# A change to a kernel

A Trainium2 kernel in Tile for eight cores. Each change is traced through the code before it is run; then its result is given, and at the end why.

## The inputs

From the reference program:

~~~python
kernel_name = 'mk_decoder_preln_d1_seqx_r8_ae37d6'
~~~

The reference program's inputs, by name, type and shape, before any split over the cores:

~~~text
x: bfloat16 [32, 64, 512]
ctx_4096: bfloat16 [32, 64, 512]
L0_attn_qkv_w: bfloat16 [12288, 512]
L0_attn_out_w: bfloat16 [512, 4096]
L0_attn_gate_w: bfloat16 [4096, 512]
L0_attn_norm_w: bfloat16 [4096]
L0_xattn_Wq: bfloat16 [64, 64]
L0_xattn_bq: bfloat16 [64]
L0_xattn_Wk: bfloat16 [64, 64]
L0_xattn_bk: bfloat16 [64]
L0_xattn_Wv: bfloat16 [64, 64]
L0_xattn_bv: bfloat16 [64]
L0_ffn_identity: bfloat16 [512, 512]
~~~

## The kernel

This version passes the check below.

~~~python
from contextlib import ExitStack
import ml_dtypes
import numpy as np
import concourse.bass as bass
import concourse.tile as tile
from concourse import mybir
BF = mybir.dt.bfloat16
F32 = mybir.dt.float32
ALU = mybir.AluOpType
ACT = mybir.ActivationFunctionType
AX = mybir.AxisListType
GROUPS = [list(range(8))]
ALL = ("core_a", "core_b", "hbm")
NJ = 4
NH = 4
def input_shard_spec():
    return {
        "L0_attn_qkv_w": (ALL, None),
        "L0_attn_gate_w": (ALL, None),
        "L0_attn_out_w": (None, ALL),
        "L0_attn_norm_w": (ALL,),
    }
def _constants():
    heads, layer, n_layers = 32, 1, 32
    base = 1.0 / 2.0 ** (8.0 / heads)
    factor = 1.0 - layer / (n_layers - 1 + 1e-5) + 1e-5
    slope = base ** (np.arange(heads) + 1.0) * factor
    p = np.arange(128)
    same = (p[:, None] // 64) == (p[None, :] // 64)
    diff = p[None, :] - p[:, None]
    keep = same & (diff >= 0)
    mask = np.where(keep[None], np.exp(-slope[:, None, None] * np.maximum(diff, 0)[None]), 0.0)
    mask = mask.reshape(8, NH, 128, 128).transpose(0, 2, 1, 3).reshape(8, 128, NH * 128)
    ident = np.eye(128)
    sel = np.zeros((128, 4, 128))
    for t in range(4):
        for c in range(16):
            sel[c::16, t, 4 * c + t] = 1.0
            sel[c::16, t, 64 + 4 * c + t] = 1.0
    twice = np.zeros((128, 128))
    twice[:64] = np.concatenate([np.eye(64), np.eye(64)], axis=1)
    common = np.concatenate([ident, sel.reshape(128, 512), twice], axis=1)
    return mask.astype(ml_dtypes.bfloat16), common.astype(ml_dtypes.bfloat16)
def kernel(tc, ins, outs):
    nc = tc.nc
    mask_np, common_np = _constants()
    mask_d = nc.inline_tensor(mask_np, name="decay_mask")
    common_d = nc.inline_tensor(common_np, name="ident_sel")
    x, ctx = ins["x"], ins["ctx_4096"]
    qkvw, gw, ow = ins["L0_attn_qkv_w"], ins["L0_attn_gate_w"], ins["L0_attn_out_w"]
    with ExitStack() as es:
        P = es.enter_context(tc.sbuf_pool(name="const", bufs=1))
        W = es.enter_context(tc.sbuf_pool(name="work", bufs=3))
        S = es.enter_context(tc.sbuf_pool(name="small", bufs=4))
        PS = es.enter_context(tc.psum_pool(name="psum", bufs=2))
        es.enter_context(nc.allow_non_contiguous_dma(reason="small parameter vectors"))
        ET = mybir.EngineType
        es.enter_context(tc.manual_schedule(engines={ET.PE, ET.Activation, ET.DVE, ET.SP}))
        common = P.tile([128, 768], BF, name="common")
        ident = common[:, 0:128]
        sel = common[:, 128:640].rearrange("p (t c) -> p t c", t=4)
        twice = common[:, 640:768]
        ctxs = P.tile([128, 4, 512], BF, name="ctxs")
        wqk = P.tile([128, 3, 128], BF, name="wqk")
        bqk = P.tile([128, 3], BF, name="bqk")
        uf = P.tile([128, 1], F32, name="uf")
        bvf = P.tile([128, 1], F32, name="bvf")
        xs = [P.tile([128, 4, 512], BF, name=f"xs{j}") for j in range(NJ)]
        xT = [P.tile([128, 4, 4, 128], BF, name=f"xT{j}") for j in range(NJ)]
        wqkT = P.tile([128, 4, 4, 256], BF, name="wqkT")
        wvT = P.tile([128, 4, 512], BF, name="wvT")
        gT = P.tile([128, 4, 512], BF, name="gT")
        oT = P.tile([128, 4, 512], BF, name="oT")
        STP = [P.tile([128, 4, 128], BF, name=f"oS{i}") for i in range(NH)]
        iT = P.tile([128, 4, 4, 128], BF, name="iT")
        idn = xs[0]
        nw = P.tile([128, 4], BF, name="nw")
        nwf = P.tile([128, 4], F32, name="nwf")
        mask = P.tile([128, 4, 128], BF, name="mask")
        xres = P.tile([128, 3, 512], BF, name="xres")
        ones = P.tile([128, 128], BF, name="ones")
        mhalf = P.tile([128, 4], F32, name="mhalf")
        epst = P.tile([128, 1], F32, name="epst")
        amat = P.tile([128, 128], BF, name="amat")
        wvp = P.tile([128, 128], BF, name="wvp")
        wvH = P.tile([128, 2, 128], BF, name="wvH")
        wvD = P.tile([128, 128], BF, name="wvD")
        PT = [P.tile([128, 4, 4, 128], BF, name=f"PT{j}") for j in range(NJ)]
        xresb = P.tile([128, 512], F32, name="xresb")
        recv01 = P.tile([128, 514], BF, name="recv01")
        recv2 = P.tile([128, 514], BF, name="recv2")
        recv3 = P.tile([128, 2056], BF, name="recv3")
        gath01 = P.tile([128, 8, 512], BF, name="gath01")
        gath2 = P.tile([64, 8, 512], BF, name="gath2")
        gath3 = [P.tile([64, 8, 256], BF, name=f"gath3{h}") for h in range(2)]
        res01 = P.tile([128, 512], BF, name="res01")
        res2 = P.tile([128, 512], BF, name="res2")
        res3 = [P.tile([128, 256], BF, name=f"res3{h}") for h in range(2)]
        part = {}
        scr = P.tile([128, 1], F32, name="scr")
        warm = P.tile([128, 512], BF, name="warm")
        xv = x.rearrange("(j t h) c f -> j (h c) t f", j=4, t=4, h=2)
        nc.sync.dma_start(out=xs[0][:, 0], in_=xv[0][:, 0])
        nc.scalar.dma_start(out=xs[0][:, 1], in_=xv[0][:, 1])
        nc.gpsimd.dma_start(out=common[:, 0:128], in_=common_d[:, 0:128])
        nc.scalar.dma_start(out=xs[0][:, 2:4], in_=xv[0][:, 2:4])
        nc.vector.memset(warm[:], 0.0)
        nc.vector.memset(wqk[:], 0.0)
        nc.vector.memset(bqk[:], 0.0)
        nc.vector.memset(mhalf[:], -0.5)
        nc.vector.memset(epst[:], 1e-5)
        nc.vector.memset(ones[:], 1.0)
        nc.vector.memset(wvD[:], 0.0)
        nc.vector.memset(wvH[:], 0.0)
        nc.vector.memset(ctxs[64:128], 0.0)
        nc.scalar.dma_start(out=wqk[0:64, 0, 0:64], in_=ins["L0_xattn_Wq"][:, :])
        nc.scalar.dma_start(out=wqk[0:64, 1, 0:64], in_=ins["L0_xattn_Wk"][:, :])
        nc.scalar.activation(out=nwf[:, 0:1], in_=mhalf[:, 0:1], func=ACT.Silu)
        def ctx_of(p):
            return ctx.rearrange("(j r) c f -> r c j f", j=4)[bass.ds(p, 1)].rearrange("o c j f -> (o c) j f")
        gpid = nc.gpsimd.partition_id()
        nc.gpsimd.dma_start(out=bqk[0:64, 0:1], in_=ins["L0_xattn_bq"].rearrange("(p o) -> p o", o=1))
        nc.gpsimd.dma_start(out=ctxs[0:64, 0:2], in_=ctx_of(gpid)[:, 0:2])
        for i in range(NH):
            nc.sync.dma_start_transpose(out=wvT[:, :, i * 128:(i + 1) * 128],
                                        in_=qkvw[i * 384 + 256:i * 384 + 384, :])
        for i in range(NH):
            nc.sync.dma_start_transpose(out=wqkT[:, :, i, :], in_=qkvw[i * 384:i * 384 + 256, :])
        pid = nc.sync.partition_id()
        nc.sync.dma_start(out=xs[1][:], in_=xv[1])
        nc.sync.dma_start(out=mask[:], in_=mask_d[bass.ds(pid, 1), :, :].rearrange("o p (i n) -> (o p) i n", i=4))
        nc.sync.dma_start(out=wqk[0:64, 2, 0:64], in_=ins["L0_xattn_Wv"][:, :])
        nc.sync.dma_start(out=bqk[0:64, 2:3], in_=ins["L0_xattn_bv"].rearrange("(p o) -> p o", o=1))
        nc.sync.dma_start(out=ctxs[0:64, 2:4], in_=ctx_of(pid)[:, 2:4])
        nc.sync.dma_start_transpose(out=gT[:], in_=gw[:, :])
        nc.sync.dma_start(out=common[:, 128:768], in_=common_d[:, 128:768])
        nc.sync.dma_start(out=xs[2][:], in_=xv[2])
        nc.sync.dma_start(out=nw[:], in_=ins["L0_attn_norm_w"].rearrange("(i p) -> p i", p=128))
        nc.sync.dma_start(out=xs[3][:], in_=xv[3])
        nc.sync.dma_start_transpose(out=oT[:], in_=ow[:, :])
        def late_loads():
            nc.sync.dma_start(out=idn[:], in_=ins["L0_ffn_identity"].rearrange("(b p) k -> p b k", p=128))
            xrv = x.rearrange("(j r) c f -> r c j f", j=4)[bass.ds(pid, 1)].rearrange("o c j f -> (o c) j f")
            nc.sync.dma_start(out=xres[64:128, 0, :], in_=xrv[:, 1])
            nc.sync.dma_start(out=xres[0:64, 0, :], in_=xrv[:, 0])
            nc.sync.dma_start(out=xres[0:64, 1:3, :], in_=xrv[:, 2:4])
            nc.sync.dma_start(out=xres[64:128, 1, :], in_=warm[64:128, :])
            nc.sync.dma_start(out=xres[64:128, 2, :], in_=xrv[:, 3])
            nc.sync.dma_start(out=recv2[64:128, 0:512], in_=warm[64:128, :])
            nc.vector.memset(recv2[64:128, 512:514], 0.0)
        def warm_up(n, tag="mm", bufs=4):
            ps = PS.tile([128, 512], F32, name="pw", tag=tag, bufs=bufs)
            for k in range(n):
                nc.tensor.matmul(ps[:], lhsT=warm[:, 0:128], rhs=warm[:], start=k == 0, stop=k == n - 1)
        def rstd_of(var_ap, n, p, eps, scale, tag):
            t = S.tile([p, n], F32, name=f"ve_{tag}", tag=f"ve_{tag}")
            nc.vector.tensor_scalar(out=t[:], in0=var_ap, scalar1=scale, scalar2=eps, op0=ALU.mult, op1=ALU.add)
            r = S.tile([p, n], F32, name=f"rs_{tag}", tag=f"rs_{tag}")
            nc.gpsimd.tensor_tensor(out=r[:], in0=t[:], in1=mhalf[0:p, 0:n], op=ALU.pow)
            return r
        def rstd_act(var_ap, scale, tag):
            sd = S.tile([128, 1], F32, name=f"sd_{tag}", tag=f"sd_{tag}")
            nc.scalar.activation(out=sd[:], in_=var_ap, func=ACT.Sqrt, scale=scale, bias=epst[:])
            r = S.tile([128, 1], F32, name=f"rc_{tag}", tag=f"rc_{tag}")
            nc.vector.reciprocal(out=r[:], in_=sd[:])
            return r
        lnr = {}
        lst = {}
        def ln_stat(j, t):
            if t == 0:
                lst[j] = S.tile([128, 4, 6], F32, name="st4", bufs=2)
            nc.vector.bn_stats(out=lst[j][:, t, :], in_=xs[j][:, t, :])
            if t == 3:
                mv = S.tile([128, 4, 2], F32, name="mv4")
                for u in range(4):
                    nc.vector.bn_aggr(out=mv[:, u, :], in_=lst[j][:, u, :])
                r = rstd_of(mv[:, :, 1], 4, 128, 1e-5, 1.0, "x4")
                for u in range(4):
                    lnr[j, u] = (mv[:, u, 0:1], r[:, u:u + 1])
        hst, hmv = {}, {}
        def ln_bn(t):
            hst[t] = S.tile([128, 6], F32, name="st", tag="st1")
            nc.vector.bn_stats(out=hst[t][:], in_=xs[0][:, t, :])
        def ln_aggr(t):
            hmv[t] = S.tile([128, 2], F32, name="mv", tag="mv1")
            nc.vector.bn_aggr(out=hmv[t][:], in_=hst[t][:])
        def ln_rstd(t):
            r = rstd_of(hmv[t][:, 1:2], 1, 128, 1e-5, 1.0, "x1")
            lnr[0, t] = (hmv[t][:, 0:1], r[:])
        def ln_apply(j, t, dst):
            m, r = lnr[j, t]
            (nc.gpsimd if j > 1 else nc.vector).tensor_scalar(out=dst, in0=xs[j][:, t, :], scalar1=m, scalar2=r, op0=ALU.subtract, op1=ALU.mult)
        xnh = {}
        def ln_norm(t):
            xnh[t] = W.tile([128, 512], BF, name="xn", bufs=4)
            ln_apply(0, t, xnh[t][:])
        def ln_head(t):
            xn = xnh[t]
            ps = PS.tile([128, 4, 128], BF, name="pxT", tag="sa", bufs=2)
            for k in range(4):
                nc.tensor.transpose(ps[:, k, :], xn[:, k * 128:(k + 1) * 128], ident)
            for sl in ((slice(0, 2), slice(2, 4)) if t < 2 else (slice(0, 4),)):
                nc.scalar.copy(out=xT[0][:, t, sl], in_=ps[:, sl])
        xn4 = {}
        def ln_rows(j, t):
            if t == 0:
                xn4[j] = W.tile([128, 4, 512], BF, name="xn4", bufs=2)
            ln_apply(j, t, xn4[j][:, t, :])
            if t == 3:
                nc.sync.dma_start_transpose(out=xT[j][:].rearrange("p t k n -> p (t k) n"),
                                            in_=xn4[j][:].rearrange("p t f -> p (t f)"))
        def xattn_setup():
            tp = PS.tile([128, 130], F32, name="tp", tag="p2", bufs=2)
            nc.tensor.matmul(tp[:, 0:128], lhsT=wqk[:, 0, :], rhs=wqk[:, 1, :], start=True, stop=True)
            nc.tensor.matmul(tp[:, 128:129], lhsT=wqk[:, 1, :], rhs=bqk[:, 0:1], start=True, stop=True)
            nc.scalar.copy(out=amat[:], in_=tp[:, 0:128])
            nc.scalar.copy(out=uf[:], in_=tp[:, 128:129])
        def xattn_setup1():
            tp = PS.tile([128, 128], F32, name="tp1", tag="p2", bufs=2)
            nc.tensor.matmul(tp[:], lhsT=wqk[:, 2, :], rhs=ident, start=True, stop=True)
            nc.vector.tensor_copy(out=wvp[:], in_=tp[:])
        def xattn_setup2():
            tp = PS.tile([128, 132], F32, name="tp2", tag="p2", bufs=2)
            nc.tensor.matmul(tp[:, 0:64], lhsT=twice, rhs=wvp[:, 0:64], start=True, stop=True)
            nc.tensor.matmul(tp[:, 64:65], lhsT=twice, rhs=bqk[:, 2:3], start=True, stop=True)
            for h in range(2):
                nc.vector.tensor_copy(out=wvD[h * 64:(h + 1) * 64, h * 64:(h + 1) * 64], in_=tp[h * 64:(h + 1) * 64, 0:64])
                nc.vector.tensor_copy(out=wvH[h * 64:(h + 1) * 64, h, 0:64], in_=tp[h * 64:(h + 1) * 64, 0:64])
            nc.vector.tensor_copy(out=bvf[:], in_=tp[:, 64:65])
        qk, prob = {}, {}
        def xattn_qk(j):
            q = W.tile([128, 512], BF, name="xq", bufs=3)
            ps = PS.tile([128, 512], F32, name="pqk", tag="p2", bufs=2)
            nc.tensor.matmul(ps[:], lhsT=amat[:], rhs=ctxs[:, j, :], start=True, stop=True)
            nc.vector.tensor_scalar(out=q[:], in0=ps[:], scalar1=uf[:], scalar2=None, op0=ALU.add)
            qk[j] = q
        def xattn_r(j, t):
            q = qk[j]
            if t == 0:
                prob[j] = (W.tile([128, 4, 512], BF, name="prob", tag="prob", bufs=2),
                           S.tile([128, 4], F32, name="psums"), S.tile([128, 4], F32, name="nmax"))
            pr, sm, nm = prob[j]
            ps = PS.tile([128, 512], F32, name="pR", tag="p2", bufs=2)
            nc.tensor.matmul(ps[:], lhsT=q[:, t * 128:(t + 1) * 128], rhs=ctxs[:, j, :], start=True, stop=True)
            nc.vector.tensor_reduce(out=nm[:, t:t + 1], in_=ps[:], axis=AX.X, op=ALU.max, negate=True)
            if t:
                xattn_scale(j, t - 1)
            nc.scalar.activation(out=pr[:, t, :], in_=ps[:], func=ACT.Exp, bias=nm[:, t:t + 1], accum_out=sm[:, t:t + 1])
        def xattn_scale(j, t):
            pr, sm, nm = prob[j]
            rc = S.tile([128, 1], F32, name="prec")
            nc.vector.reciprocal(out=rc[:], in_=sm[:, t:t + 1])
            nc.vector.tensor_scalar(out=pr[:, t, :], in0=pr[:, t, :], scalar1=rc[:], scalar2=None, op0=ALU.mult)
            if j < 3 and t == 3:
                nc.sync.dma_start_transpose(out=PT[j][:].rearrange("p t k n -> p (t k) n"),
                                            in_=pr[:].rearrange("p t f -> p (t f)"))
        def prob_transpose(j, t, copy=nc.vector.tensor_copy):
            ps = PS.tile([128, 4, 128], BF, name="pPT", tag="sa", bufs=2)
            for k in range(4):
                nc.tensor.transpose(ps[:, k, :], prob[j][0][:, t, k * 128:(k + 1) * 128], ident)
            copy(out=PT[j][:, t], in_=ps[:])
        qT, kT, gS, vS, GT, SQ, ST = {}, {}, {}, {}, {}, {}, {}
        def proj(j, lhs, func, scale, tag):
            ps = PS.tile([128, 512], F32, name="pj", tag="mm", bufs=4)
            for kk in range(4):
                nc.tensor.matmul(ps[:], lhsT=lhs[:, kk, :], rhs=xT[j][:, :, kk, :], start=kk == 0, stop=kk == 3)
            o = W.tile([128, 512], BF, name=f"o{tag}", tag=f"o{tag}", bufs=4)
            nc.scalar.activation(out=o[:], in_=ps[:], func=func, scale=scale)
            return o
        def unit_qk(j, i):
            qT[j, i] = proj(j, wqkT[:, :, i, 0:128], ACT.Silu, 1.0, "q")
            for f, a in side.get((j, f"M{i}"), ()):
                f(*a)
            kT[j, i] = proj(j, wqkT[:, :, i, 128:256], ACT.Silu, 1.0, "k")
        def unit_g(j, i):
            gS[j, i] = proj(j, gT[:, :, i * 128:(i + 1) * 128], ACT.Tanh, 0.5, "g")
        psV = {}
        def v_half(j, t, h, ks=range(4)):
            if h == 0 and 0 in ks:
                psV[j, t] = PS.tile([128, 512], F32, name="pv", tag="mm", bufs=4)
            sl = slice(h * 256, (h + 1) * 256)
            for kk in ks:
                nc.tensor.matmul(psV[j, t][:, sl], lhsT=xT[j][:, t, kk, :], rhs=wvT[:, kk, sl], start=kk == 0, stop=kk == 3)
            if h == 1:
                v_done(j, t)
        def unit_v(j, t):
            psV[j, t] = PS.tile([128, 512], F32, name="pv", tag="mm", bufs=4)
            for kk in range(4):
                nc.tensor.matmul(psV[j, t][:], lhsT=xT[j][:, t, kk, :], rhs=wvT[:, kk, :], start=kk == 0, stop=kk == 3)
            v_done(j, t)
        def v_done(j, t):
            ps = psV[j, t]
            o = W.tile([128, 512], BF, name="ov", bufs=7)
            nc.scalar.activation(out=o[:], in_=ps[:], func=ACT.Silu)
            vS[j, t] = o
        def unit_s(j, i):
            ps = PS.tile([128, 4, 128], F32, name="pS", tag="sa")
            for t in range(4):
                sl = slice(t * 128, (t + 1) * 128)
                nc.tensor.matmul(ps[:, t, :], lhsT=kT[j, i][:, sl], rhs=qT[j, i][:, sl], start=True, stop=True)
            o = STP[i]
            nc.vector.tensor_tensor(out=o[:], in0=ps[:], in1=mask[:, i:i + 1, :].to_broadcast([128, 4, 128]), op=ALU.mult)
            ST[j, i] = o
        def unit_s4(j):
            for a in (0, 2):
                ps = PS.tile([128, 2, 4, 64], F32, name="pS4", tag="sa", bufs=2)
                s4[a] = ps
                for i in (a, a + 1):
                    for t in range(4):
                        for h in range(2):
                            sl = slice(t * 128 + 64 * h, t * 128 + 64 * h + 64)
                            nc.tensor.matmul(ps[64 * h:64 * h + 64, i - a, t, :], lhsT=kT[j, i][:, sl], rhs=qT[j, i][:, sl],
                                             start=True, stop=True)
        def mask4(j, i):
            for h in range(2):
                sl = slice(64 * h, 64 * h + 64)
                nc.vector.tensor_tensor(out=STP[i][sl, :, sl], in0=s4[i // 2 * 2][sl, i % 2],
                                        in1=mask[sl, i:i + 1, sl].to_broadcast([64, 4, 64]), op=ALU.mult)
            ST[j, i] = STP[i]
        s4 = {}
        def unit_t(j, i, tag="sa"):
            ps = PS.tile([128, 512], F32, name="pA", tag=tag, bufs=2)
            for t in range(4):
                nc.tensor.matmul(ps[:, t * 128:(t + 1) * 128], lhsT=vS[j, t][:, i * 128:(i + 1) * 128],
                                 rhs=ST[j, i][:, t, :], start=True, stop=True)
            g = W.tile([128, 512], BF, name="GT", bufs=6)
            sq = W.tile([128, 512], BF, name="SQ", bufs=8)
            nc.vector.scalar_tensor_tensor(out=g[:], in0=gS[j, i][:], scalar=1.0, in1=ps[:], op0=ALU.add, op1=ALU.mult)
            nc.scalar.activation(out=sq[:], in_=ps[:], func=ACT.Square)
            GT[j, i], SQ[j, i] = g, sq
        psO = {}
        def unit_o(j, t, heads=range(NH)):
            if 0 in heads:
                psO[j, t] = PS.tile([128, 512], F32, name="pO", tag="mm", bufs=4)
            ps = psO[j, t]
            for i in heads:
                nc.tensor.matmul(ps[:], lhsT=GT[j, i][:].rearrange("p (n t) -> p t n", t=4)[:, t, :], rhs=oT[:, i, :],
                                 start=i == 0, stop=i == NH - 1)
            if NH - 1 in heads:
                dst = part[j][:, t, 0:512] if j < 3 else part[j][:, last_col(t):last_col(t) + 512]
                if j in (1, 2) or t % 2:
                    nc.scalar.copy(out=dst, in_=ps[:])
                else:
                    nc.vector.tensor_copy(out=dst, in_=ps[:])
        def unit_ohead(j, i):
            for t in range(4):
                unit_o(j, t, (i,))
        def sq_add(j, a, b):
            nc.vector.tensor_tensor(out=SQ[j, a][:], in0=SQ[j, a][:], in1=SQ[j, b][:], op=ALU.add)
        def last_col(t):
            return t * 512 + (8 if t else 0)
        def ss_dst(j):
            return part[j][:, :, 512:513] if j < 3 else part[j][:, 512:520].rearrange("p (t w) -> p t w", w=2)[:, :, 0:1]
        def unit_ss(j, heads=range(NH)):
            if j < 3:
                nc.vector.memset(part[j][:, :, 513:514], 0.0)
            ps = PS.tile([128, 4, 2], F32, name="pSS", tag="sa")
            for t in range(4):
                for i in heads:
                    nc.tensor.matmul(ps[:, t, 0:1], lhsT=SQ[j, i][:].rearrange("p (n t) -> p t n", t=4)[:, t, :], rhs=ones[:, 0:1],
                                     start=i == heads[0], stop=i == heads[-1])
            nc.vector.tensor_copy(out=ss_dst(j), in_=ps[:, :, 0:1])
        cc = [None]
        def reduce_to(j, dst):
            with tc.collective(replica_groups=GROUPS, shared_outs=[dst], shared_ins=[part[j][:]], sems=1) as c:
                inc = c.remote_dma_broadcast_einops(dst, part[j][:], remote_sem=c.sems[0],
                                                    reduce="R (S c) t f -> S (c t) f", op=ALU.add)
                c.wait_inc(c.sems[0], inc, acquire=[dst], acquire_for_writing=[part[j][:]])
        def open_last():
            cc[0] = es.enter_context(tc.collective(
                replica_groups=GROUPS, shared_outs=[t[:] for t in (recv3, gath2, *gath3)], sems=6))
        def exchange():
            c = cc[0]
            for k, lo, hi in ((0, 0, 512), (4, 512, 1032), (5, 1032, 2056)):
                sem, sl = c.sems[k], slice(lo, hi)
                inc = c.remote_dma_broadcast_einops(recv3[:, sl], part[3][:, sl], remote_sem=sem,
                                                    rearrange="R (S c) f -> S (R c) f")
                c.wait_inc(sem, inc, acquire=[recv3[:, sl]])
        def gather(c, sem, dst, src):
            inc = c.remote_dma_broadcast_einops(dst, src, remote_sem=sem, repeat="R p f -> S p R f")
            c.wait_inc(sem, inc, acquire=[dst])
        ov = outs[0].rearrange("(j r) c f -> j c r f", j=NJ)
        def store(eng, j, src, sl=slice(0, 512)):
            eng.dma_start(out=ov[j][:, :, sl], in_=src)
        class Rows:
            pass
        def stats(src, n, tag):
            st = S.tile([n, 6], F32, name=f"st_{tag}", tag=f"st_{tag}")
            mv = S.tile([n, 2], F32, name=f"mv_{tag}", tag=f"mv_{tag}")
            nc.vector.bn_stats(out=st[:], in_=src)
            nc.vector.bn_aggr(out=mv[:], in_=st[:])
            return mv, rstd_of(mv[:, 1:2], 1, n, 1e-5, 1.0, tag)
        def transposed(src, n, tag, by_dma):
            o = W.tile([128, 4, n], BF, name=tag, tag=f"{tag}{by_dma}", bufs=1)
            if by_dma:
                nc.sync.dma_start_transpose(out=o[:], in_=src[:])
                return o
            ps = PS.tile([128, 4, n], BF, name="psT", tag="p2", bufs=2)
            for t in range(4):
                nc.tensor.transpose(ps[:, t, :], src[:, t * 128:(t + 1) * 128], ident[0:n, 0:n])
            nc.scalar.copy(out=o[:], in_=ps[:])
            return o
        def p2_x1(b):
            n = b.n
            rs = rstd_of(b.recv[:, 512:513], 1, n, 1e-5, 1.0 / 4096.0, f"s{n}")
            b.x1 = W.tile([n, 512], BF, name="x1", tag=f"x1{n}", bufs=1)
            nc.vector.scalar_tensor_tensor(out=b.x1[:], in0=b.recv[:, 0:512], scalar=rs[:], in1=b.xres, op0=ALU.mult, op1=ALU.add)
        def p2_tr1(b):
            b.x1T = transposed(b.x1, b.n, "x1T", b is b01)
            b.mv1, b.r1 = stats(b.x1[:], b.n, f"y{b.n}")
        def p2_attn(b):
            ps = PS.tile([b.n, 512], F32, name="psX", tag="p2", bufs=2)
            w = 128 // len(b.js)
            for t in range(4):
                for h, j in enumerate(b.js):
                    nc.tensor.matmul(ps[h * w:(h + 1) * w, :], lhsT=b.x1T[:, t, h * w:(h + 1) * w],
                                     rhs=PT[j][:, :, t, :], start=t == 0, stop=t == 3)
            b.yn = W.tile([b.n, 512], BF, name="yn", tag=f"yn{b.n}", bufs=1)
            nc.vector.tensor_scalar(out=b.yn[:], in0=ps[:], scalar1=b.mv1[:, 0:1], scalar2=b.r1[:], op0=ALU.subtract, op1=ALU.mult)
        def p2_norm(b):
            b.mv1, b.r1 = stats(b.x1[:], b.n, "yv")
        def p2_xn(b):
            b.xn = W.tile([b.n, 512], BF, name="xnv", bufs=1)
            nc.vector.tensor_scalar(out=b.xn[:], in0=b.x1[:], scalar1=b.mv1[:, 0:1], scalar2=b.r1[:], op0=ALU.subtract, op1=ALU.mult)
        def p2_v(b):
            ps = PS.tile([128, 4, b.n], F32, name="psVT", tag="p2", bufs=2)
            for t in range(4):
                nc.tensor.matmul(ps[:, t, :], lhsT=b.xn[:, t * 128:(t + 1) * 128], rhs=wvD[:], start=True, stop=True)
            b.vT = W.tile([128, 4, b.n], BF, name="vT", bufs=1)
            nc.scalar.copy(out=b.vT[:], in_=ps[:])
        def p2_av(b):
            ps = PS.tile([b.n, 512], F32, name="psX", tag="p2", bufs=2)
            for t in range(4):
                nc.tensor.matmul(ps[:], lhsT=b.vT[:, t, :], rhs=PT[b.js[0]][:, :, t, :], start=t == 0, stop=t == 3)
            b.x2 = W.tile([b.n, 512], BF, name="x2", tag="x2v", bufs=1)
            nc.vector.scalar_tensor_tensor(out=b.x2[:], in0=ps[:], scalar=bvf[0:b.n, :], in1=b.x1[:], op0=ALU.add, op1=ALU.add)
        def p2_o(b):
            n = b.n
            ps = PS.tile([n, 512], F32, name="psV", tag="p2", bufs=2)
            nc.tensor.matmul(ps[:], lhsT=wvD[0:n, 0:n], rhs=b.yn[:], start=True, stop=True)
            b.x2 = W.tile([n, 512], BF, name="x2", tag=f"x2{n}", bufs=1)
            nc.vector.scalar_tensor_tensor(out=b.x2[:], in0=ps[:], scalar=bvf[0:n, :], in1=b.x1[:], op0=ALU.add, op1=ALU.add)
        def p2_tr2(b):
            b.x2T = transposed(b.x2, b.n, "x2T", b is b01)
            b.mv2, b.r2 = stats(b.x2[:], b.n, f"z{b.n}")
        def p2_ffn(b):
            p2_ffn_rows(b)
            p2_res(b)
        def p2_ffn_rows(b):
            b.psF = ps = PS.tile([b.n, 512], F32, name="psF", tag="p2", bufs=2)
            for t in range(4):
                nc.tensor.matmul(ps[:], lhsT=b.x2T[:, t, :], rhs=iT[:, :, t, :], start=t == 0, stop=t == 3)
        def p2_res(b):
            nc.vector.scalar_tensor_tensor(out=b.res[:], in0=b.psF[:], scalar=b.r2[:], in1=b.x2[:], op0=ALU.mult, op1=ALU.add)
        def p2_out01(b):
            with tc.collective(replica_groups=GROUPS, shared_outs=[gath01[:]], sems=1) as c:
                gather(c, c.sems[0], gath01[:], b.res[:])
            for h in range(2):
                store(nc.sync, h, gath01[h * 64:(h + 1) * 64])
        def p2_out2(b):
            gather(cc[0], cc[0].sems[1], gath2[:], b.res[0:64, :])
            store(nc.sync, 2, gath2[:])
        b01, b2 = Rows(), Rows()
        b01.n, b01.js, b01.recv, b01.xres, b01.res = 128, (0, 1), recv01, xres[:, 0, :], res01
        b2.n, b2.js, b2.recv, b2.xres, b2.res = 128, (2,), recv2, xres[:, 1, :], res2
        def tail():
            HS = (slice(0, 256), slice(256, 512))
            psS = PS.tile([128, 2], F32, name="psS", tag="mm", bufs=4)
            ps = [PS.tile([128, 256], F32, name="psY", tag="mm", bufs=4) for _ in range(2)]
            def add(t, h):
                lo = last_col(t) + h * 256
                nc.tensor.matmul(ps[h][:], lhsT=sel[:, t, :], rhs=recv3[:, lo:lo + 256], start=t == 0, stop=t == 3)
            p2_ffn_rows(b2)
            for t in range(2):
                prob_transpose(3, t, nc.scalar.copy)
            for t in range(4):
                nc.tensor.matmul(psS[:], lhsT=sel[:, t, :], rhs=recv3[:, 512 + 2 * t:514 + 2 * t], start=t == 0, stop=t == 3)
            rs = rstd_of(psS[:, 0:1], 1, 128, 1e-5, 1.0 / 4096.0, "s128")
            for t in range(2):
                for h in range(2):
                    add(t, h)
            p2_res(b2)
            p2_out2(b2)
            for h in range(2):
                for t in (2, 3):
                    add(t, h)
            x1 = W.tile([128, 512], BF, name="x1", tag="x1t", bufs=1)
            x1T = W.tile([128, 4, 128], BF, name="x1T", tag="x1Tt", bufs=1)
            wvr = W.tile([128, 2, 128], BF, name="wvr", bufs=1)
            st = S.tile([128, 2, 6], F32, name="st1t")
            mv1 = S.tile([128, 2], F32, name="mv_y128", tag="mv_y128")
            for h in range(2):
                nc.vector.scalar_tensor_tensor(out=x1[:, HS[h]], in0=ps[h][:], scalar=rs[:], in1=xresb[:, HS[h]],
                                               op0=ALU.mult, op1=ALU.add)
            prob_transpose(3, 2, nc.scalar.copy)
            for h in range(2):
                psx = PS.tile([128, 2, 128], BF, name="psT", tag="p2", bufs=2)
                for t in range(2):
                    lo = (2 * h + t) * 128
                    nc.tensor.transpose(psx[:, t, :], x1[:, lo:lo + 128], ident)
                nc.scalar.copy(out=x1T[:, 2 * h:2 * h + 2], in_=psx[:])
            for h in range(2):
                nc.vector.bn_stats(out=st[:, h, :], in_=x1[:, HS[h]])
            nc.vector.bn_aggr(out=mv1[:], in_=st[:].rearrange("p a b -> p (a b)"))
            negm = S.tile([128, 1], F32, name="negm")
            nc.vector.tensor_scalar(out=negm[:], in0=mv1[:, 0:1], scalar1=-1.0, scalar2=None, op0=ALU.mult)
            r1 = rstd_act(mv1[:, 1:2], 1.0, "y")
            nc.vector.tensor_scalar(out=wvr[:], in0=wvH[:], scalar1=r1[:], scalar2=None, op0=ALU.mult)
            psX = [PS.tile([128, 256], F32, name="psX2", tag="mm", bufs=4) for _ in range(2)]
            psT = [PS.tile([128, 2, 128], F32, name="psX2T", tag="p2", bufs=2) for _ in range(2)]
            for h in range(2):
                nc.tensor.matmul(psX[h][:], lhsT=ident, rhs=x1[:, HS[h]], start=True, stop=False, skip_group_check=True)
            psA = PS.tile([128, 256], F32, name="psX", tag="sa", bufs=2)
            for t in range(4):
                for h in range(2):
                    cs = slice(64 * h, 64 * h + 64)
                    nc.tensor.matmul(psA[cs, :], lhsT=x1T[:, t, cs], rhs=PT[3][:, 2 * h:2 * h + 2, t, :], start=t == 0, stop=t == 3)
            for t in range(4):
                nc.tensor.matmul(psT[t // 2][:, t % 2, :], lhsT=x1[:, t * 128:(t + 1) * 128], rhs=ident,
                                 start=t % 2 == 0, stop=False, skip_group_check=True)
            yn = W.tile([128, 256], BF, name="yn", tag="ynt", bufs=1)
            nc.scalar.activation(out=yn[:], in_=psA[:], func=ACT.Identity, bias=negm[:])
            x2T = W.tile([128, 4, 128], BF, name="x2T", tag="x2Tt", bufs=1)
            st2 = S.tile([128, 2, 6], F32, name="st2t")
            mv2 = S.tile([128, 2], F32, name="mv_z128", tag="mv_z128")
            for h in range(2):
                nc.tensor.matmul(psX[h][:], lhsT=wvr[:, h, :], rhs=yn[:], start=False, stop=True, skip_group_check=True)
                for t in (2 * h, 2 * h + 1):
                    nc.tensor.matmul(psT[h][:, t % 2, :], lhsT=yn[:, (t % 2) * 128:(t % 2 + 1) * 128], rhs=wvr[:, h, :],
                                     start=False, stop=t % 2 == 1, skip_group_check=True)
                nc.scalar.copy(out=x2T[:, 2 * h:2 * h + 2], in_=psT[h][:])
            for h in range(2):
                nc.vector.bn_stats(out=st2[:, h, :], in_=psX[h][:])
            nc.vector.bn_aggr(out=mv2[:], in_=st2[:].rearrange("p a b -> p (a b)"))
            x2 = W.tile([128, 512], BF, name="x2", tag="x2t", bufs=1)
            nc.scalar.copy(out=x2[:, HS[0]], in_=psX[0][:])
            r2 = rstd_act(mv2[:, 1:2], 1.0, "z")
            nc.scalar.copy(out=x2[:, HS[1]], in_=psX[1][:])
            psF = [PS.tile([128, 256], F32, name="psF", tag="sa", bufs=2) for _ in range(2)]
            for t0 in (0, 2):
                for h in range(2):
                    for t in (t0, t0 + 1):
                        nc.tensor.matmul(psF[h][:], lhsT=x2T[:, t, :], rhs=iT[:, 2 * h:2 * h + 2, t, :], start=t == 0, stop=t == 3)
            c = cc[0]
            for h in range(2):
                nc.vector.scalar_tensor_tensor(out=res3[h][:], in0=psF[h][:], scalar=r2[:], in1=x2[:, HS[h]], op0=ALU.mult, op1=ALU.add)
                gather(c, c.sems[2 + h], gath3[h][:], res3[h][0:64, :])
                store(nc.sync, 3, gath3[h][:], HS[h])
        def weights_o():
            nc.vector.tensor_scalar(out=nwf[:], in0=nw[:], scalar1=0.5, scalar2=None, op0=ALU.mult)
            for i in range(NH):
                nc.gpsimd.tensor_scalar(out=oT[:, i, :], in0=oT[:, i, :], scalar1=nwf[:, i:i + 1], scalar2=None, op0=ALU.mult)
        def ffn_centre(b):
            st = S.tile([128, 6], F32, name="stI")
            mv = S.tile([128, 2], F32, name="mvI")
            nc.vector.bn_stats(out=st[:], in_=idn[:, b, :])
            nc.vector.bn_aggr(out=mv[:], in_=st[:])
            nc.vector.tensor_scalar(out=idn[:, b, :], in0=idn[:, b, :], scalar1=mv[:, 0:1], scalar2=None, op0=ALU.subtract)
        def tail_residual():
            nc.vector.tensor_scalar(out=xresb[:], in0=xres[:, 2, :], scalar1=bvf[:], scalar2=None, op0=ALU.add)
        def ffn_weights():
            nc.sync.dma_start_transpose(out=iT[:].rearrange("p b k n -> p (b k) n"), in_=idn[:].rearrange("p b k -> p (b k)"))
        side = {}
        def beside(key, fn, *a):
            side.setdefault(key, []).append((fn, a))
        def step(key, fn, *a):
            fn(*a)
            for f, b in side.get(key, ()):
                f(*b)
        def exp_table():
            nc.scalar.activation(out=scr[:], in_=mhalf[:, 0:1], func=ACT.Exp)
        def spread(j, keys_s, keys_r):
            for t in range(4):
                beside(keys_s[t], ln_stat, j, t)
            for t in range(4):
                beside(keys_r[t], ln_rows, j, t)
        beside((0, "Q2"), xattn_setup1)
        beside((1, "V0"), late_loads)
        spread(1, [(0, "Q0")] * 2 + [(0, "Q1")] * 2, [(0, "Q2")] * 4)
        beside((0, "Q3"), xattn_setup2)
        beside((2, "V1"), xattn_qk, 2)
        beside((3, "V2"), xattn_qk, 3)
        rs = [(j, t) for j in range(4) for t in range(4)]
        slots = [(0, k) for k in ("G2", "T1", "G3")]
        slots += [(1, k) for k in ("G0", "O0", "G1", "O1", "G2")]
        slots += [(2, "G0"), (2, "G2"), (2, "G3"), (2, "T2")] + [(3, "O2"), (3, "O3"), (3, "G1"), (3, "G2")]
        beside((3, "V3"), exp_table)
        beside((3, "Q0"), prob_transpose, 3, 3)
        last = ((1, "O0"), (1, "G3"), (3, "V0"), (3, "G3"))
        for (j, t), key in zip(rs, slots):
            beside(key, xattn_r, j, t)
            if t == 3:
                beside(last[j], xattn_scale, j, 3)
        beside((0, "G2"), weights_o)
        spread(2, [(1, f"V{t}") for t in range(4)], [(1, "Q0")] * 4)
        spread(3, [(1, f"Q{t}") for t in range(4)], [(1, "Q3")] * 4)
        for b in range(4):
            beside((1, "Q0" if b < 2 else "Q1"), ffn_centre, b)
        beside((1, "Q1"), ffn_weights)
        beside((2, "V1"), unit_ss, 0, (0,))
        beside((2, "V2"), reduce_to, 0, recv01[0:64, :])
        beside((2, "O3"), reduce_to, 1, recv01[64:128, :])
        beside((3, "O3"), reduce_to, 2, recv2[0:64, :])
        for fn, key in zip((p2_x1, p2_tr1, p2_attn, p2_o, p2_tr2, p2_ffn, p2_out01),
                           ((2, "Q2"), (2, "Q3"), (3, "V1"), (3, "V3"), (3, "O1"), (3, "G1"), (3, "G1"))):
            beside(key, fn, b01)
        beside((3, "G2"), open_last)
        beside((2, "O0"), tail_residual)
        for fn, key in zip((p2_x1, p2_norm, p2_xn, p2_v, p2_av, p2_tr2),
                           ((3, "G3"), (3, "M0"), (3, "M1"), (3, "M2"), (3, "Q2"), (3, "Q3"))):
            beside(key, fn, b2)
        for j in range(3):
            beside((j, "Q3"), exp_table)
        for b in (1, 2, 3):
            beside((1, "G3"), sq_add, 0, 0, b)
        for f, t in ((ln_bn, 0), (ln_aggr, 0), (ln_rstd, 0), (ln_bn, 1), (ln_aggr, 1), (ln_norm, 0), (ln_rstd, 1),
                     (ln_bn, 2), (ln_norm, 1), (ln_aggr, 2), (ln_rstd, 2), (ln_bn, 3), (ln_aggr, 3), (ln_norm, 2),
                     (ln_rstd, 3), (ln_norm, 3)):
            f(t)
        warm_up(9)
        ln_head(0)
        xattn_setup()
        v_half(0, 0, 0, (0, 1))
        ln_head(1)
        v_half(0, 0, 0, (2, 3))
        xattn_qk(0)
        xattn_qk(1)
        v_half(0, 1, 0)
        ln_head(2)
        v_half(0, 0, 1)
        v_half(0, 1, 1)
        ln_head(3)
        step((0, "V2"), unit_v, 0, 2)
        step((0, "V3"), unit_v, 0, 3)
        for j in range(NJ):
            if j:
                for t in range(4):
                    step((j, f"V{t}"), unit_v, j, t)
                    if t == 0:
                        unit_t(j - 1, 3)
                part[j - 1] = W.tile([128, 4, 514], BF, name="part", bufs=2)
            if j > 1:
                for t in range(4):
                    if t == j:
                        unit_ss(j - 1, (0,))
                    elif t == 0:
                        for b in (1, 2, 3):
                            sq_add(j - 1, 0, b)
                    step((j, f"O{t}"), unit_o, j - 1, t)
            if j < NJ - 1:
                for i in range(NH):
                    step((j, f"Q{i}"), unit_qk, j, i)
                    if i and j not in (1,):
                        unit_s(j, i - 1)
                for i in range(NH):
                    step((j, f"G{i}"), unit_g, j, i)
                    if i == 0 and j in (1,):
                        unit_s4(j)
                        for k in range(2):
                            mask4(j, k)
                    elif i == 0:
                        unit_s(j, 3)
                    else:
                        step((j, f"T{i - 1}"), unit_t, j, i - 1)
                        if i == 1 and j in (1,):
                            for k in (2, 3):
                                mask4(j, k)
                    if j == 1:
                        step((j, f"O{i}"), unit_o, j - 1, i)
            else:
                for i in range(NH):
                    step((j, f"G{i}"), unit_g, j, i)
                for i in range(NH):
                    step((j, f"Q{i}"), unit_qk, j, i)
                    if i:
                        unit_s(j, i - 1)
                    if i > 1:
                        unit_t(j, i - 2)
        j = NJ - 1
        nc.scalar.activation(out=scr[:], in_=epst[:], func=ACT.Sqrt)
        part[j] = W.tile([128, 2056], BF, name="part", bufs=2)
        nc.vector.memset(part[j][:, 512:520], 0.0)
        unit_ohead(j, 0)
        unit_s(j, 3)
        unit_t(j, 2, "p2")
        unit_ohead(j, 1)
        sq_add(j, 0, 1)
        unit_t(j, 3)
        unit_ohead(j, 2)
        sq_add(j, 0, 2)
        unit_o(j, 0, (3,))
        unit_o(j, 1, (3,))
        unit_ss(j, (0, 3))
        unit_o(j, 2, (3,))
        unit_o(j, 3, (3,))
        exchange()
        tail()
~~~

## The check

Each version is built for the chip and then run in the instruction-level simulator with its race detector on. The run must end, and the outputs must be finite and agree with the reference within bounds. A version can fail by a data race, a semaphore race, a deadlock, NaN or inf, wrong values, a read of memory that it has not written, or a refusal by the build. The simulator fills memory that was never written with NaN and refuses most reads of bytes that still belong to an earlier tile. Tile gives a tile its slot at its first write; tiles of one tag take their slots in the order in which the code first writes them, while other ready work may be reordered; a deadlock over slots is found when the kernel is built.

## Change 1, to the kernel above

~~~diff
--- before.py
+++ after.py
@@ -650,11 +650,11 @@
             if j < NJ - 1:
                 for i in range(NH):
                     step((j, f"Q{i}"), unit_qk, j, i)
-                    if i and j not in (1,):
+                    if i and j not in (0,):
                         unit_s(j, i - 1)
                 for i in range(NH):
                     step((j, f"G{i}"), unit_g, j, i)
-                    if i == 0 and j in (1,):
+                    if i == 0 and j in (0,):
                         unit_s4(j)
                         for k in range(2):
                             mask4(j, k)
@@ -662,7 +662,7 @@
                         unit_s(j, 3)
                     else:
                         step((j, f"T{i - 1}"), unit_t, j, i - 1)
-                        if i == 1 and j in (1,):
+                        if i == 1 and j in (0,):
                             for k in (2, 3):
                                 mask4(j, k)
                     if j == 1:
~~~

### Trace

1. The diff, in order.
   - Hunk 1, first condition: `j not in (1,)` becomes `j not in (0,)`. `unit_s(j, i - 1)` is no longer called in the Q loop of block 0 and now is in that of block 1. It touches PSUM tag "sa" and `STP[0..2]`.
   - Hunk 1, second condition: `i == 0 and j in (0,)`. `unit_s4` and `mask4` for heads 0 and 1 move to block 0, and block 1 takes the `elif` with `unit_s(1, 3)`. It touches two "sa" tiles, `s4`, `STP[0]`, `STP[1]`, `STP[3]`.
   - Hunk 2: `mask4` for heads 2 and 3 moves to block 0 after T0. It touches `s4[2]`, `STP[2]`, `STP[3]`.

2. PSUM slots in block 0. `ps = PS.tile([128, 2, 4, 64], F32, name="pS4", tag="sa", bufs=2)` takes 2*4*64*4 = 2048 bytes, one bank, and there are two, a = 0 and a = 2. Both slots of "sa" are then held. `mask4(0, 0)` and `mask4(0, 1)` read `s4[0]` and finish with its slot. At i = 1, `unit_t(0, 0)` takes a "sa" tile, which can use the slot of `s4[0]`. Then `mask4(0, 2)` and `mask4(0, 3)` release `s4[2]`, and `unit_t(0, 1)` at i = 2 can take that. The side work at (0, "G2") and (0, "T1") is `xattn_r`, on tag "p2". Nothing waits in a circle.

3. Operands of `unit_s4(0)`. `kT[0, i]` and `qT[0, i]` for i = 0..3 are all written in the Q loop before G0, and tags "oq" and "ok" have `bufs=4`, so all four live together. Output rows 64*h to 64*h+63 start at 0 or 64, which are legal column positions. Across four t and two heads each 64-row half has 2*4*64 = 512 columns, so every element of the PSUM tile is written before `mask4` reads it.

4. What do `mask4` writes cover? `sl = slice(64 * h, 64 * h + 64)` and `out=STP[i][sl, :, sl]`. For h = 0 that is partitions 0-63, columns 0-63 of each t; for h = 1, partitions 64-127, columns 64-127. The off-diagonal quarters, partitions 0-63 with columns 64-127 and partitions 64-127 with columns 0-63, get no write: 2*64*4*64 = 32768 elements per head.

5. Does anything else put zeros there before block 0's `unit_t`? `STP = [P.tile([128, 4, 128], BF, name=f"oS{i}") for i in range(NH)]` has bufs=1 in the const pool. The memsets near the start name `warm`, `wqk`, `bqk`, `mhalf`, `epst`, `ones`, `wvD`, `wvH` and `ctxs[64:128]`; `STP` is absent. No DMA targets it. The only other writer is `unit_s`, with `out=o[:]` over the full 128 x 4 x 128 tile, where the mask's zeros fill the off-diagonal quarters because `same` is false there.

6. Who used to come first? Before the change, `unit_s(0, 0..3)` wrote all of `STP`, and `mask4(1, i)` later rewrote only the diagonal, relying on zeros left behind. Now `unit_s` first runs in block 1, at Q1, after block 0's T0, T1, T2 and after `unit_t(0, 3)` following V0 of block 1.

7. First reader: `unit_t(0, 0)` at G1 of block 0, with `lhsT=vS[j, t][:, i * 128:(i + 1) * 128]` and `rhs=ST[j, i][:, t, :]`. The rhs is all 128 partitions by 128 columns. For t = 0, column 0 sums over partitions 0-127, and partitions 64-127 of that column were never written. The same holds for all four t and heads 0 to 3. The simulator holds NaN in such bytes; a NaN times any value of `vS` stays NaN, so `pA`, `GT[0, 0]` and `SQ[0, 0]` would be NaN throughout.

8. Remaining places. Block 1 now runs `unit_s(1, 0..3)` with full tiles, so `ST[1, i]` is sound; `unit_t(0, 3)` reads `STP[3]` earlier in the code than `unit_s(1, 3)` rewrites it, and Tile tracks that write-after-read. Blocks 2 and 3 are unchanged. "sa" in block 1 then follows the pattern of block 2.

9. Weighing. The slots, operands and order in steps 2, 3 and 8 hold. The certain fault, on every schedule, is the matmul in `unit_t(0, 0)` reading the unwritten off-diagonal quarters of `STP[0]`. NaN in later values is its consequence, so the forecast is a read of memory never written, with NaN as the neighbouring label.

Verdict before the run: it reads memory that it has not written, or goes out of bounds (chance of passing: 2 in 100).

### Result

The version read memory that it had not written, or went out of bounds.

~~~text
concourse.bass_interp.WorkerFailure: Worker process crashed during simulation: 1 (exit code 1), 2 (exit code 1), 3 (exit code 1), 4 (exit code 1), 5 (exit code 1), 6 (exit code 1), 7 (exit code 1), 8 (exit code 1)
Worker 1 raised RuntimeError: Attempt to read data for sbuf tensor oS0_126 (id: 24) accessed memory that's partially uninitialized
(The other workers' errors are in this exception's `raised`, and on stderr.)
~~~

## Trying a fix

Steps 4 to 7 found this fault. The message's oS0_126 is `STP[0]`, named `oS0`, and the partially uninitialized bytes are its off-diagonal quarters. All four `STP` tiles need zeros before `mask4(0, i)`; one initial memset each covers every head.

~~~diff
--- before.py
+++ after.py
@@ -113,4 +113,6 @@
         nc.vector.memset(wvD[:], 0.0)
         nc.vector.memset(wvH[:], 0.0)
+        for i in range(NH):
+            nc.vector.memset(STP[i][:], 0.0)
         nc.vector.memset(ctxs[64:128], 0.0)
         nc.scalar.dma_start(out=wqk[0:64, 0, 0:64], in_=ins["L0_xattn_Wq"][:, :])
~~~

The four memsets write every byte of `STP` before `mask4` overwrites the diagonal quarters, so `unit_t` in block 0 reads zeros off the diagonal. Later full writes by `unit_s` keep zeros there. No tile is added, and the memsets need no input, so space and slot waits stay as traced. The small remaining risk is an ordering fault in the moved "sa" work that the first read hid. Chance of passing: 94 in 100.

The patched version passed the check.

The pass confirms that the moved code, with zeros supplied first, meets the check; it was not run on a chip. The patch cures the fault and keeps the whole change. It writes the diagonal quarters once more than needed: zeroing only the off-diagonal quarters before `unit_t(0, i)` would also do, for instance beside `mask4`.

## Why change 1 failed

When a partial writer fills a persistent tile, every other byte that a matmul reader takes must have been written by something else before that read. `same` in `_constants` makes the mask exactly zero in the off-diagonal quarters, so the reader needs zeros there. Before the change block 0's `unit_s` left them there, and block 1's `mask4` kept them. By the code, a chip would sum whatever bytes SBUF held (not run).

The trace in hindsight. The forecast was right. Steps 4 and 5 decided it, and they hold; step 4's 32768 elements are half of the 65536 of each tile.

Step 2 leaves out that `weights_o` also stands beside (0, "G2"); it takes no PSUM tile, so the slot argument holds.

The failing run stopped at the uninitialized read, before any NaN was reported. The patched version keeps the moved calls of block 0 and block 1, and its pass bears out steps 2, 3 and 8 on slots, operands and order in the simulator.

To carry over. When a change reorders a full-tile writer and a partial writer of one persistent buffer, list which elements the partial writer leaves out and find who writes them before the first full-tile read.
